# A change to a kernel

A Trainium2 kernel in Tile for eight cores. Each change is traced through the code before it is run; then its result is given, and at the end why.

## The reference

~~~python
import numpy as np
import jax
import jax.numpy as jnp
def _softmax(x, axis=-1):
    return jax.nn.softmax(x, axis=axis)
def _gelu(x):
    return jax.nn.gelu(x, approximate=True)
def _silu(x):
    return jax.nn.silu(x)
def _sigmoid(x):
    return jax.nn.sigmoid(x)
def _layernorm(x, axis=-1, eps=1e-5):
    m = jnp.mean(x, axis=axis, keepdims=True)
    v = jnp.var(x, axis=axis, keepdims=True)
    return (x - m) / jnp.sqrt(v + eps)
def _scatter_add(tgt, idx, src, axis=0):
    return tgt.at[idx].add(src)
def _segment_sum(src, seg, n):
    return jax.ops.segment_sum(src, seg, n)
kernel_name = 'mk_adj_resnorm_d2_adj_256_7b468e'
def setup_float32(seed: int = 0):
    np.random.seed(seed)
    _w = jnp.asarray
    def _rec_inputs():
        import jax
        import jax.numpy as jnp
        _gk = jax.random.key(0)
        x = -0.0002928 + 1 * jax.random.normal(jax.random.fold_in(_gk, 1), (16, 1024, 256), jnp.float32)
        _w = (1.0 + jnp.arange(1024, dtype=jnp.float32)) ** -0.5
        _w = _w / _w.mean()
        _pij = jnp.clip(0.0078125 * _w[:, None] * _w[None, :], 0.0, 1.0)
        _a = jax.random.uniform(jax.random.fold_in(_gk, 2), (1024, 1024)) < _pij
        _a = jnp.logical_or(_a, jnp.swapaxes(_a, -1, -2))
        _a = jnp.logical_or(_a, jnp.eye(1024, dtype=bool))
        _af = _a.astype(jnp.float32)
        _af = _af * jax.random.uniform(jax.random.fold_in(_gk, 3), (1024, 1024), jnp.float32, 0.05, 5.06092)
        adj = _af
        return x, adj
    x, adj = _rec_inputs()
    def _L0_gnn_setup():
        import jax, jax.numpy as jnp
        import numpy as np
        HEADS = 4
        key = jax.random.key(0)
        k1, k2, k3 = jax.random.split(key, 3)
        B, N, C = (16, 1024, 256)
        x = jax.random.normal(k1, (B, N, C), dtype=jnp.float32)
        para = jnp.ones((1, C, 32, 32), dtype=jnp.float32)
        adj = jax.random.normal(k2, (N, N), dtype=jnp.float32)
        kv_w = jax.random.normal(k3, (C, 2 * C), dtype=jnp.float32) * 0.02
        return {'x': x, 'para': para, 'adj': adj, 'kv_w': kv_w}
    _L0_gnn_all = _L0_gnn_setup()
    _L0_gnn_in = {k: v for k, v in _L0_gnn_all.items() if k in ('para', 'kv_w', )}
    del _L0_gnn_all
    def _L1_gnn_setup():
        import jax, jax.numpy as jnp
        import numpy as np
        EPS = 1e-05
        def _batchnorm(x, gamma, beta):
            mu = jnp.mean(x, axis=0)
            var = jnp.var(x, axis=0)
            return (x - mu) * jax.lax.rsqrt(var + EPS) * gamma + beta
        key = jax.random.key(0)
        ks = jax.random.split(key, 4)
        b, n, d, h, o = (32, 2048, 256, 512, 256)
        features = jax.random.normal(ks[0], (b, n, d), dtype=jnp.float32)
        A = jax.random.uniform(ks[1], (n, n), dtype=jnp.float32)
        lim1 = float(np.sqrt(6.0 / (d + h)))
        W1 = jax.random.uniform(ks[2], (h, d), minval=-lim1, maxval=lim1, dtype=jnp.float32)
        b1 = jnp.zeros((h,), jnp.float32)
        lim2 = float(np.sqrt(6.0 / (h + o)))
        W2 = jax.random.uniform(ks[3], (o, h), minval=-lim2, maxval=lim2, dtype=jnp.float32)
        b2 = jnp.zeros((o,), jnp.float32)
        g1 = jnp.ones((h,), jnp.float32)
        be1 = jnp.zeros((h,), jnp.float32)
        g2 = jnp.ones((o,), jnp.float32)
        be2 = jnp.zeros((o,), jnp.float32)
        return {'features': features, 'A': A, 'W1': W1, 'b1': b1, 'g1': g1, 'be1': be1, 'W2': W2, 'b2': b2, 'g2': g2, 'be2': be2}
    _L1_gnn_all = _L1_gnn_setup()
    _L1_gnn_in = {k: v for k, v in _L1_gnn_all.items() if k in ('W1', 'b1', 'g1', 'be1', 'W2', 'b2', 'g2', 'be2', )}
    del _L1_gnn_all
    return {
        "x": x,
        "adj": adj,
        "L0_gnn_para": _L0_gnn_in["para"],
        "L0_gnn_kv_w": _L0_gnn_in["kv_w"],
        "L1_gnn_W1": _L1_gnn_in["W1"],
        "L1_gnn_b1": _L1_gnn_in["b1"],
        "L1_gnn_g1": _L1_gnn_in["g1"],
        "L1_gnn_be1": _L1_gnn_in["be1"],
        "L1_gnn_W2": _L1_gnn_in["W2"],
        "L1_gnn_b2": _L1_gnn_in["b2"],
        "L1_gnn_g2": _L1_gnn_in["g2"],
        "L1_gnn_be2": _L1_gnn_in["be2"],
    }
def reference_float32(x, adj, L0_gnn_para, L0_gnn_kv_w, L1_gnn_W1, L1_gnn_b1, L1_gnn_g1, L1_gnn_be1, L1_gnn_W2, L1_gnn_b2, L1_gnn_g2, L1_gnn_be2):
    import jax
    import jax.numpy as jnp
    def _L0_gnn_ref(x, para, adj, kv_w):
        import jax, jax.numpy as jnp
        import numpy as np
        HEADS = 4
        B, N, C = x.shape
        h = HEADS
        hd = C // h
        fea = jnp.transpose(x, (0, 2, 1))
        c_adj = jnp.mean(fea, axis=1)
        diff = c_adj[:, None, :] - c_adj[:, :, None]
        A = jnp.abs(jnp.abs(jax.nn.sigmoid(diff) - 0.5) - 0.5) * 2.0
        A_s = (A + jnp.transpose(A, (0, 2, 1))) * 0.5
        Wg = adj[None, :, :] * A_s
        g = jnp.einsum('bcn,bnm->bcm', fea, Wg)
        g = jax.nn.relu(g * para.reshape(1, C, N))
        q = jnp.transpose(g, (0, 2, 1)).reshape(B, N, h, hd).transpose(0, 2, 1, 3)
        kv = (x @ kv_w).reshape(B, N, 2, h, hd).transpose(2, 0, 3, 1, 4)
        k, v = (kv[0], kv[1])
        scale = (1.0 + 1e-06) / (np.sqrt(hd) + 1e-06)
        attn = jax.nn.softmax(jnp.einsum('bhnd,bhmd->bhnm', q, k) * scale, axis=-1)
        out = jnp.einsum('bhnm,bhmd->bhnd', attn, v)
        return out.transpose(0, 2, 1, 3).reshape(B, N, C)
    def _L1_gnn_ref(features, A, W1, b1, g1, be1, W2, b2, g2, be2):
        import jax, jax.numpy as jnp
        import numpy as np
        EPS = 1e-05
        def _batchnorm(x, gamma, beta):
            mu = jnp.mean(x, axis=0)
            var = jnp.var(x, axis=0)
            return (x - mu) * jax.lax.rsqrt(var + EPS) * gamma + beta
        b, n, d = features.shape
        A_norm = A + jnp.eye(n, dtype=A.dtype)
        deg = jnp.sum(A_norm, axis=0) + jnp.sum(A_norm, axis=1) - jnp.diagonal(A_norm)
        dinv = jax.lax.rsqrt(deg)
        A_hat = A_norm * dinv[:, None] * dinv[None, :]
        agg = jnp.einsum('nm,bmd->bnd', A_hat, features)
        x = agg.reshape(-1, d)
        h = jax.nn.relu(_batchnorm(x @ W1.T + b1, g1, be1))
        out = h @ W2.T + b2
        out = _batchnorm(out, g2, be2)
        return out.reshape(b, n, -1)
    x = _layernorm(x + _L0_gnn_ref(x, L0_gnn_para, adj, L0_gnn_kv_w), axis=-1)
    x = _layernorm(x + _L1_gnn_ref(x, adj, L1_gnn_W1, L1_gnn_b1, L1_gnn_g1, L1_gnn_be1, L1_gnn_W2, L1_gnn_b2, L1_gnn_g2, L1_gnn_be2), axis=-1)
    return x
_drawn_inputs = setup_float32
def setup_float32(seed=0):
    import zlib
    import numpy as np
    out = dict(_drawn_inputs(seed))
    spreads = {'L0_gnn_para': (1.0, 0.2),
     'L1_gnn_b1': (0.0, 0.1),
     'L1_gnn_g1': (1.0, 0.2),
     'L1_gnn_be1': (0.0, 0.1),
     'L1_gnn_b2': (0.0, 0.1),
     'L1_gnn_g2': (1.0, 0.2),
     'L1_gnn_be2': (0.0, 0.1)}
    factors = {}
    for name, (base, spread) in spreads.items():
        noise = np.random.default_rng([zlib.crc32(name.encode()), seed]).standard_normal(out[name].shape)
        drawn = base * np.exp(spread * noise) if base else spread * noise
        out[name] = jnp.asarray(drawn.astype(out[name].dtype))
    for name, factor in factors.items():
        out[name] = (out[name] * factor).astype(out[name].dtype)
    return out
def setup_inputs():
    return {k: jnp.asarray(v).astype(jnp.bfloat16) for k, v in setup_float32(0).items()}
def reference(**inputs):
    out = reference_float32(**{k: v.astype(jnp.float32) for k, v in inputs.items()})
    return jax.tree.map(lambda v: v.astype(jnp.bfloat16), out)
~~~

## The kernel

This version passes the check below. Lines that stand in the diff are not repeated here, as marked.

~~~python
# ... lines 1 to 12 stand in the diff
NT = 8
C = 256
H = 512
HEADS = 4
HD = 64
# ... lines 18 to 25 stand in the diff
    para, kv_w = ins["L0_gnn_para"], ins["L0_gnn_kv_w"]
    W1, g1, be1 = ins["L1_gnn_W1"], ins["L1_gnn_g1"], ins["L1_gnn_be1"]
    W2, g2, be2 = ins["L1_gnn_W2"], ins["L1_gnn_g2"], ins["L1_gnn_be2"]
    out = outs[0]
    scale = float((1.0 + 1e-06) / (np.sqrt(HD) + 1e-06))
    with tc.sbuf_pool(name="const", bufs=1) as cp, \
         tc.sbuf_pool(name="work", bufs=2) as wp, \
         tc.sbuf_pool(name="pp", bufs=2) as pp, \
         tc.psum_pool(name="ps_s", bufs=2) as pss, \
# ... lines 35 to 78 stand in the diff
        dinvb = cp.tile([P, N], F32, name="dinvb")
        dinv = cp.tile([P, NT], F32, name="dinv")
        hstats = cp.tile([P, 4, 4, 6], F32, name="hstats")
        w1T = cp.tile([P, 2, H], BF, name="w1T")
        w2T = cp.tile([P, 4, C], BF, name="w2T")
        for b in range(NB):
            nc.gpsimd.memset(v[b][:, :, :, HD:HD + 1], 1.0)
        def gen_bf():
# ... lines 87 to 155 stand in the diff
            nc.vector.tensor_tensor(out=lo[:], in0=dinv[:], in1=hi[:], op=OP.subtract)
            hi32 = wp.tile([P, NT], F32, name="dhi32")
            nc.vector.tensor_copy(hi32[:], hi[:])
            for half in range(2):
                bc = gen()
# ... lines 161 to 266 stand in the diff
        snd1 = cp.tile([P, 2, 4], F32, name="snd1")
        msq = cp.tile([P, 4], F32, name="msq")
        nc.vector.tensor_copy(snd1[:, 0, :], mv1[:, :, 0])
        nc.vector.tensor_tensor(out=msq[:], in0=mv1[:, :, 0], in1=mv1[:, :, 0], op=OP.mult)
        nc.vector.tensor_tensor(out=snd1[:, 1, :], in0=msq[:], in1=mv1[:, :, 1], op=OP.add)
        rcv1 = cp.tile([P, 8, 8], F32, name="rcv1")
        with tc.collective(replica_groups=GROUPS, shared_outs=[rcv1[:]], sems=1) as cc:
# ... lines 274 to 374 stand in the diff
~~~

## The check

Each version is built for the chip and then run in the instruction-level simulator with its race detector on. The run must end, and the outputs must be finite and agree with the reference within bounds. A version can fail by a data race, a semaphore race, a deadlock, NaN or inf, wrong values, a read of memory that it has not written, or a refusal by the build. The simulator fills memory that was never written with NaN and refuses most reads of bytes that still belong to an earlier tile. Tile gives a tile its slot at its first write; tiles of one tag take their slots in the order in which the code first writes them, while other ready work may be reordered; a deadlock over slots is found when the kernel is built. The race detector takes semaphore waits and drains, with what follows from them, as order. Queue order serves between TensorE's matmuls and transposes, except in the row-tile case below; on another engine it does not order a compute instruction's write after an earlier compute instruction's read, whatever the distance. It also counts as data races, when nothing orders them, two engines on one PSUM bank and 32-partition quadrant, reads included; two matmuls from different row tiles of one tiling mode into one bank and quadrant; and two Pool instructions in which different Q7 cores both read or both write the same 16 partitions, the cores being counted from each operand's start partition. A wait on an engine's compute instruction covers its earlier compute instructions. Most reads of SBUF or PSUM bytes last written under another tensor's name are refused, padding included.

## Change 1, to the kernel above

~~~diff
--- before.py
+++ after.py
@@ -1,12 +1,18 @@
 import numpy as np
 import concourse.bass as bass
 from concourse import mybir
+from concourse.libnrt import (
+    PhysicalAddress,
+    get_dma_mask_from_physical,
+    logical_to_physical_core_id,
+)
 from concourse.masks import make_identity
 BF = mybir.dt.bfloat16
 F32 = mybir.dt.float32
 ACT = mybir.ActivationFunctionType
 OP = mybir.AluOpType
 AX = mybir.AxisListType
+ENG = mybir.EngineType
 P = 128
 NB = 2
 N = 1024
@@ -18,8 +24,23 @@
 EPS = 1e-5
 ROWS = 16 * 1024
 GROUPS = [list(range(8))]
+PIECES = [2, 2, 4, 4, 4]
 def input_shard_spec():
     return {"x": (("core_a", "core_b", "hbm"), None, None)}
+class Filler:
+    def __init__(self):
+        self.gens = []
+    def add(self, *gens):
+        self.gens.extend(gens)
+    def take(self, n):
+        while n > 0 and self.gens:
+            try:
+                next(self.gens[0])
+                n -= 1
+            except StopIteration:
+                self.gens.pop(0)
+    def drain(self):
+        self.take(10 ** 9)
 def kernel(tc, ins, outs):
     nc = tc.nc
     x, adj = ins["x"], ins["adj"]
@@ -35,44 +56,50 @@
          tc.psum_pool(name="ps_o", bufs=2) as pso, \
          tc.psum_pool(name="ps_g", bufs=2) as psg:
         xs = [cp.tile([P, NT, C], BF, name=f"xs{b}") for b in range(NB)]
-        for b in range(NB):
-            nc.sync.dma_start(out=xs[b][:], in_=x[b].rearrange("(t p) c -> p t c", p=P))
         kvw = cp.tile([P, 2, 512], BF, name="kvw")
+        adjs = cp.tile([P, NT, N], BF, name="adjs")
+        par = cp.tile([P, 2, N], BF, name="par")
+        w1 = cp.tile([P, 4, C], BF, name="w1")
+        w2 = cp.tile([P, 2, H], BF, name="w2")
+        gb1 = cp.tile([P, 2, 4], BF, name="gb1")
+        gb2 = cp.tile([P, 2, 2], BF, name="gb2")
+        def load_x(b, i, eng):
+            eng.dma_start(out=xs[b][:, 4 * i:4 * i + 4, :], in_=x[b, 512 * i:512 * i + 512, :].rearrange("(t p) c -> p t c", p=P))
+        def load_adj(i, eng):
+            eng.dma_start(out=adjs[:, 2 * i:2 * i + 2, :], in_=adj[256 * i:256 * i + 256, :].rearrange("(t p) c -> p t c", p=P))
+        load_x(0, 0, nc.sync)
+        load_x(0, 1, nc.scalar)
+        load_adj(0, nc.sync)
         nc.scalar.dma_start(out=kvw[:], in_=kv_w.rearrange("(t p) c -> p t c", p=P))
-        adjs = cp.tile([P, NT, N], BF, name="adjs")
-        for q in range(4):
-            nc.sync.dma_start(out=adjs[:, 2 * q:2 * q + 2, :], in_=adj[256 * q:256 * q + 256, :].rearrange("(t p) c -> p t c", p=P))
-        par = cp.tile([P, 2, N], BF, name="par")
-        nc.scalar.dma_start(out=par[:], in_=para[0].rearrange("(t p) a b -> p t (a b)", p=P))
-        w1 = cp.tile([P, 4, C], BF, name="w1")
-        nc.scalar.dma_start(out=w1[:], in_=W1.rearrange("(t p) c -> p t c", p=P))
-        w2 = cp.tile([P, 2, H], BF, name="w2")
-        nc.scalar.dma_start(out=w2[:], in_=W2.rearrange("(t p) c -> p t c", p=P))
-        gb1 = cp.tile([P, 2, 4], BF, name="gb1")
+        load_adj(1, nc.sync)
+        load_x(1, 0, nc.sync)
+        load_x(1, 1, nc.sync)
+        load_adj(2, nc.sync)
+        load_adj(3, nc.sync)
+        nc.sync.dma_start(out=par[:], in_=para[0].rearrange("(t p) a b -> p t (a b)", p=P))
+        nc.sync.dma_start(out=w1[:], in_=W1.rearrange("(t p) c -> p t c", p=P))
+        nc.sync.dma_start(out=w2[:], in_=W2.rearrange("(t p) c -> p t c", p=P))
         nc.gpsimd.dma_start(out=gb1[:, 0, :], in_=g1.rearrange("(t p) -> p t", p=P))
         nc.gpsimd.dma_start(out=gb1[:, 1, :], in_=be1.rearrange("(t p) -> p t", p=P))
-        g2r = cp.tile([P, C], BF, name="g2r")
-        nc.gpsimd.dma_start(out=g2r[:], in_=g2[:].partition_broadcast(P))
-        be2r = cp.tile([P, C], BF, name="be2r")
-        nc.gpsimd.dma_start(out=be2r[:], in_=be2[:].partition_broadcast(P))
+        nc.gpsimd.dma_start(out=gb2[:, 0, :], in_=g2.rearrange("(t p) -> p t", p=P))
+        nc.gpsimd.dma_start(out=gb2[:, 1, :], in_=be2.rearrange("(t p) -> p t", p=P))
         ident = cp.tile([P, P], BF, name="ident")
         make_identity(nc, ident[:])
         cmean = cp.tile([P, P], BF, name="cmean")
         nc.vector.memset(cmean[:], 1.0 / C)
         ones = cp.tile([P, P], BF, name="ones")
         nc.vector.memset(ones[:], 1.0)
-        ones8 = cp.tile([8, P], F32, name="ones8")
-        nc.vector.memset(ones8[:], 1.0)
         mhalf = cp.tile([P, 8], F32, name="mhalf")
         nc.vector.memset(mhalf[:], -0.5)
+        epst = cp.tile([P, 1], F32, name="epst")
+        nc.vector.memset(epst[:], EPS)
         xT = [cp.tile([P, 2, N], BF, name=f"xT{b}") for b in range(NB)]
         kT = [cp.tile([P, 2, N], BF, name=f"kT{b}") for b in range(NB)]
         qT = [cp.tile([P, 2, N], BF, name=f"qT{b}") for b in range(NB)]
         v = [cp.tile([P, NT, HEADS, HD + 1], BF, name=f"v{b}") for b in range(NB)]
         wg = [cp.tile([P, NT, N], BF, name=f"wg{b}") for b in range(NB)]
         adjT = cp.tile([P, NT, N], BF, name="adjT")
-        at = [cp.tile([P, NT, C], BF, name=f"at{b}") for b in range(NB)]
-        x1 = at
+        x1 = [cp.tile([P, NT, C], BF, name=f"x1{b}") for b in range(NB)]
         x1s = [xT[b][:].rearrange("p a (t c) -> p (a t) c", c=C) for b in range(NB)]
         agT = kT
         hT = [wg[0][:, 4 * b:4 * b + 4, :] for b in range(NB)]
@@ -87,69 +114,85 @@
             return psg.tile([P, N], BF, name="genb", tag="gen")
         def gen():
             return psg.tile([P, 512], F32, name="gen", tag="gen")
-        def prep_x(b):
+        def copy_of(eng):
+            return eng.copy if eng is nc.scalar else eng.tensor_copy
+        def prep_x(b, engs):
             for ct in range(2):
                 t = gen_bf()
                 for nt in range(NT):
                     nc.tensor.transpose(t[:, nt * P:(nt + 1) * P], xs[b][:, nt, ct * P:(ct + 1) * P], ident[:])
-                nc.vector.tensor_copy(xT[b][:, ct, :], t[:])
-        def prep_wg(b):
-            cmp_ = pss.tile([P, 2, 512], F32, name="cm", tag="s")
+                copy_of(engs[ct])(xT[b][:, ct, :], t[:])
+        def prep_mean(b):
+            cm = wp.tile([P, N], F32, name="cm_sb")
             for q in range(2):
-                for ct in range(2):
-                    nc.tensor.matmul(cmp_[:, q, :], lhsT=cmean[:], rhs=xT[b][:, ct, q * 512:(q + 1) * 512], start=(ct == 0), stop=(ct == 1))
+                t = gen()
+                for ct in range(2):
+                    nc.tensor.matmul(t[:], lhsT=cmean[:], rhs=xT[b][:, ct, q * 512:(q + 1) * 512], start=(ct == 0), stop=(ct == 1))
+                nc.vector.tensor_copy(cm[:, q * 512:(q + 1) * 512], t[:])
             cnp = gen()
             for nt in range(NT):
                 for ct in range(2):
                     nc.tensor.matmul(cnp[:, nt:nt + 1], lhsT=xT[b][:, ct, nt * P:(nt + 1) * P], rhs=cmean[:, 0:1], start=(ct == 0), stop=(ct == 1))
-            cm = wp.tile([P, N], F32, name="cm_sb")
-            nc.vector.tensor_copy(cm[:].rearrange("p (a f) -> p a f", a=2), cmp_[:])
             cn = wp.tile([P, NT], F32, name="cn")
             nc.vector.tensor_scalar(out=cn[:], in0=cnp[:, 0:NT], scalar1=-0.5, scalar2=None, op0=OP.mult)
+            return cm, cn
+        def prep_wg(b, cm, cn, pool_tiles):
             for nt in range(NT):
-                th = wp.tile([P, N], BF, name="th")
+                th = wp.tile([P, N], BF, name="th", bufs=3)
                 nc.scalar.activation(th[:], cm[:], ACT.Tanh, bias=cn[:, nt:nt + 1], scale=0.5)
-                u = th
                 ti = th[:].bitcast(mybir.dt.uint16)
                 nc.vector.tensor_scalar(out=ti, in0=ti, scalar1=0x7FFF, scalar2=None, op0=OP.bitwise_and)
-                nc.vector.tensor_scalar(out=u[:], in0=th[:], scalar1=1.0, scalar2=None, op0=OP.subtract)
-                eng = nc.vector if b == 0 else nc.gpsimd
-                eng.tensor_tensor(out=wg[b][:, nt, :], in0=u[:], in1=adjs[:, nt, :], op=OP.mult)
-        def kv(b):
+                nc.vector.tensor_scalar(out=th[:], in0=th[:], scalar1=1.0, scalar2=None, op0=OP.subtract)
+                eng = nc.gpsimd if nt in pool_tiles else nc.vector
+                eng.tensor_tensor(out=wg[b][:, nt, :], in0=th[:], in1=adjs[:, nt, :], op=OP.mult)
+        def k_proj(b, eng):
             for ct in range(2):
                 for q in range(2):
                     t = gen()
                     for k in range(2):
                         nc.tensor.matmul(t[:], lhsT=kvw[:, k, ct * P:(ct + 1) * P], rhs=xT[b][:, k, q * 512:(q + 1) * 512], start=(k == 0), stop=(k == 1))
-                    nc.scalar.copy(kT[b][:, ct, q * 512:(q + 1) * 512], t[:])
+                        yield
+                    copy_of(eng)(kT[b][:, ct, q * 512:(q + 1) * 512], t[:])
+        def v_proj(b, eng):
             for n2 in range(NT // 2):
                 t = gen()
                 for j in range(2):
                     nt = 2 * n2 + j
                     for k in range(2):
                         nc.tensor.matmul(t[:, j * 256:(j + 1) * 256], lhsT=xT[b][:, k, nt * P:(nt + 1) * P], rhs=kvw[:, k, 256:512], start=(k == 0), stop=(k == 1))
-                nc.vector.tensor_copy(v[b][:, 2 * n2:2 * n2 + 2, :, 0:HD], t[:].rearrange("p (j h d) -> p j h d", j=2, h=HEADS))
-        def prep_adj():
+                    yield
+                copy_of(eng)(v[b][:, 2 * n2:2 * n2 + 2, :, 0:HD], t[:].rearrange("p (j h d) -> p j h d", j=2, h=HEADS))
+        fold = cp.tile([P, 4, 512], F32, name="fold")
+        rs = cp.tile([P, 2, NT], F32, name="rs")
+        def fold_rows(src, i, hf):
+            ts = slice(4 * hf, 4 * hf + 4)
+            nc.gpsimd.tensor_tensor(out=fold[:], in0=src[:, ts, 0:512], in1=src[:, ts, 512:1024], op=OP.add)
+            for w in (256, 128, 64):
+                nc.gpsimd.tensor_tensor(out=fold[:, :, 0:w], in0=fold[:, :, 0:w], in1=fold[:, :, w:2 * w], op=OP.add)
+            nc.vector.tensor_reduce(out=rs[:, i, ts], in_=fold[:, :, 0:64], axis=AX.X, op=OP.add)
+        def prep_adj(engs):
             for mt in range(NT):
                 t = gen_bf()
                 for nt in range(NT):
                     nc.tensor.transpose(t[:, nt * P:(nt + 1) * P], adjs[:, nt, mt * P:(mt + 1) * P], ident[:])
-                nc.scalar.copy(adjT[:, mt, :], t[:])
-                nc.gpsimd.tensor_tensor(out=adjT[:, mt, mt * P:(mt + 1) * P], in0=adjT[:, mt, mt * P:(mt + 1) * P], in1=ident[:], op=OP.add)
+                    if nt % 4 == 3:
+                        yield
+                copy_of(engs[mt % len(engs)])(adjT[:, mt, :], t[:])
+            fold_rows(adjT, 1, 0)
+            fold_rows(adjT, 1, 1)
+            for mt in range(NT):
+                dg = adjT[:, mt, mt * P:(mt + 1) * P]
+                nc.gpsimd.tensor_tensor(out=dg, in0=dg, in1=ident[:], op=OP.add)
         def prep_deg():
-            dg = gen()
-            for jt in range(NT):
-                for k in range(NT):
-                    nc.tensor.matmul(dg[:, jt:jt + 1], lhsT=adjT[:, k, jt * P:(jt + 1) * P], rhs=ones[:, 0:1], start=(k == 0), stop=False)
-                for k in range(NT):
-                    nc.tensor.matmul(dg[:, jt:jt + 1], lhsT=adjs[:, k, jt * P:(jt + 1) * P], rhs=ones[:, 0:1], start=False, stop=(k == NT - 1))
             dd = wp.tile([P, NT], F32, name="dd")
             junk = wp.tile([P, P], BF, name="junk")
             for t in range(NT):
                 nc.vector.scalar_tensor_tensor(out=junk[:], in0=adjs[:, t, t * P:(t + 1) * P], scalar=1.0, in1=ident[:], op0=OP.mult, op1=OP.mult, accum_out=dd[:, t:t + 1])
-            dsum = wp.tile([P, NT], F32, name="dsum")
-            nc.vector.tensor_tensor(out=dsum[:], in0=dg[:, 0:NT], in1=dd[:], op=OP.subtract)
-            nc.gpsimd.tensor_tensor(out=dinv[:], in0=dsum[:], in1=mhalf[:, 0:NT], op=OP.pow)
+            ds = wp.tile([P, NT], F32, name="dsum")
+            nc.vector.tensor_tensor(out=ds[:], in0=rs[:, 0, :], in1=dd[:], op=OP.subtract)
+            ds2 = wp.tile([P, NT], F32, name="dsum2")
+            nc.vector.scalar_tensor_tensor(out=ds2[:], in0=ds[:], scalar=1.0, in1=rs[:, 1, :], op0=OP.add, op1=OP.add)
+            nc.gpsimd.tensor_tensor(out=dinv[:], in0=ds2[:], in1=mhalf[:, 0:NT], op=OP.pow)
             hi = wp.tile([P, NT], BF, name="dhi")
             nc.vector.tensor_copy(hi[:], dinv[:])
             lo = wp.tile([P, NT], F32, name="dlo")
@@ -161,106 +204,140 @@
                 for j in range(4):
                     t = half * 4 + j
                     for part, src in ((0, hi32), (1, lo)):
-                        dia = wp.tile([P, P], BF, name="dia")
+                        dia = wp.tile([P, P], BF, name="dia", bufs=4)
                         nc.vector.tensor_scalar(out=dia[:], in0=ident[:], scalar1=src[:, t:t + 1], scalar2=None, op0=OP.mult)
                         nc.tensor.matmul(bc[:, j * P:(j + 1) * P], lhsT=ones[:], rhs=dia[:], start=(part == 0), stop=(part == 1))
+                    yield
                 nc.vector.tensor_copy(dinvb[:, half * 512:(half + 1) * 512], bc[:])
         def prep_w():
             for kt in range(2):
                 t = gen_bf()
                 for ot in range(4):
                     nc.tensor.transpose(t[:, ot * P:(ot + 1) * P], w1[:, ot, kt * P:(kt + 1) * P], ident[:])
+                yield
                 nc.vector.tensor_copy(w1T[:, kt, :], t[:, 0:H])
             t = gen_bf()
             for ot in range(4):
                 for ct in range(2):
                     nc.tensor.transpose(t[:, ot * C + ct * P:ot * C + (ct + 1) * P], w2[:, ct, ot * P:(ot + 1) * P], ident[:])
+                if ot % 2:
+                    yield
             nc.vector.tensor_copy(w2T[:], t[:].rearrange("p (o c) -> p o c", o=4))
-        npar = par
-        nc.vector.tensor_scalar(out=npar[:], in0=par[:], scalar1=-1.0, scalar2=None, op0=OP.mult)
-        def g(b):
-            for ct in range(2):
-                for q in range(2):
+        def q_out(b, ct, q, t):
+            sl = qT[b][:, ct, q * 512:(q + 1) * 512]
+            gp = wp.tile([P, 512], BF, name="gp")
+            nc.vector.tensor_tensor(out=gp[:], in0=t, in1=par[:, ct, q * 512:(q + 1) * 512], op=OP.mult)
+            nc.vector.tensor_scalar(out=sl, in0=gp[:], scalar1=-1.0, scalar2=0.0, op0=OP.mult, op1=OP.max)
+        def g_first(b):
+            ts = [pss.tile([P, 2, 512], F32, name="s", tag="s") for ct in range(2)]
+            for k in range(NT):
+                for ct in range(2):
+                    for q in range(2):
+                        nc.tensor.matmul(ts[ct][:, q, :], lhsT=xs[b][:, k, ct * P:(ct + 1) * P], rhs=wg[b][:, k, q * 512:(q + 1) * 512], start=(k == 0), stop=(k == NT - 1))
+            for q in range(2):
+                for ct in range(2):
+                    q_out(b, ct, q, ts[ct][:, q, :])
+        def g_fill(b):
+            for q in range(2):
+                for ct in range(2):
                     t = gen()
                     for k in range(NT):
                         nc.tensor.matmul(t[:], lhsT=xs[b][:, k, ct * P:(ct + 1) * P], rhs=wg[b][:, k, q * 512:(q + 1) * 512], start=(k == 0), stop=(k == NT - 1))
-                    sl = qT[b][:, ct, q * 512:(q + 1) * 512]
-                    gp = wp.tile([P, 512], BF, name="gp")
-                    nc.vector.tensor_tensor(out=gp[:], in0=t[:], in1=npar[:, ct, q * 512:(q + 1) * 512], op=OP.mult)
-                    nc.vector.tensor_scalar(out=sl, in0=gp[:], scalar1=0.0, scalar2=None, op0=OP.max)
-        def attn(b, q, ct):
-            p = pp.tile([P, NT, 2, 512], BF, name="p")
-            for kt in range(NT):
-                s = pss.tile([P, 2, 512], F32, name="s", tag="s")
-                for hh in range(2):
-                    nc.tensor.matmul(s[:, hh, :], lhsT=kT[b][hh * HD:(hh + 1) * HD, ct, kt * P:(kt + 1) * P],
-                                     rhs=qT[b][hh * HD:(hh + 1) * HD, ct, q * 512:(q + 1) * 512], start=True, stop=True)
-                nc.scalar.activation(p[:, kt, :, :], s[:], ACT.Exp, scale=scale)
+                        yield
+                    q_out(b, ct, q, t[:])
+        def pv_pieces(b, q, ct, p):
             for hh in range(2):
                 h = 2 * ct + hh
                 o = pso.tile([P, 4, HD + 1], F32, name="o")
                 for qt in range(4):
                     for kt in range(NT):
                         nc.tensor.matmul(o[:, qt, :], lhsT=p[:, kt, hh, qt * P:(qt + 1) * P], rhs=v[b][:, kt, h, :], start=(kt == 0), stop=(kt == NT - 1))
+                    if qt < 3:
+                        yield
                 rc = wp.tile([P, 4, 1], F32, name="rc")
                 nc.vector.reciprocal(rc[:], o[:, :, HD:HD + 1])
-                nc.vector.tensor_tensor(out=at[b][:, q * 4:(q + 1) * 4, h * HD:(h + 1) * HD], in0=o[:, :, 0:HD], in1=rc[:].to_broadcast([P, 4, HD]), op=OP.mult)
-        def rstd_pool(var_ap, w, tag):
-            ve = wp.tile([P, w], F32, name="ve" + tag)
-            nc.vector.tensor_scalar(out=ve[:], in0=var_ap, scalar1=EPS, scalar2=None, op0=OP.add)
-            r = wp.tile([P, w], F32, name="rs" + tag)
-            nc.gpsimd.tensor_tensor(out=r[:], in0=ve[:], in1=mhalf[:, 0:w], op=OP.pow)
-            return r
-        def ln1(b):
-            nc.vector.tensor_tensor(out=at[b][:], in0=at[b][:], in1=xs[b][:], op=OP.add)
-            st = wp.tile([P, NT, 6], F32, name="st")
-            mv = wp.tile([P, NT, 2], F32, name="mv")
-            for t in range(NT):
-                nc.vector.bn_stats(st[:, t, :], at[b][:, t, :])
-            for t in range(NT):
+                nc.vector.tensor_tensor(out=x1[b][:, q * 4:(q + 1) * 4, h * HD:(h + 1) * HD], in0=o[:, :, 0:HD], in1=rc[:].to_broadcast([P, 4, HD]), op=OP.mult)
+                if ct == 1 and hh == 1:
+                    ln1(b, q)
+                    if (b, q) != (0, 0):
+                        scale_x1(b, q)
+                yield
+        def ln1(b, q):
+            ts = slice(4 * q, 4 * q + 4)
+            a = x1[b]
+            nc.vector.tensor_tensor(out=a[:, ts, :], in0=a[:, ts, :], in1=xs[b][:, ts, :], op=OP.add)
+            st = wp.tile([P, 4, 6], F32, name="st")
+            mv = wp.tile([P, 4, 2], F32, name="mv")
+            for t in range(4):
+                nc.vector.bn_stats(st[:, t, :], a[:, 4 * q + t, :])
+            for t in range(4):
                 nc.vector.bn_aggr(mv[:, t, :], st[:, t, :])
-            r = rstd_pool(mv[:, :, 1], NT, "l")
-            for t in range(NT):
-                nc.vector.tensor_scalar(out=x1[b][:, t, :], in0=at[b][:, t, :], scalar1=mv[:, t, 0:1], scalar2=r[:, t:t + 1], op0=OP.subtract, op1=OP.mult)
-                nc.vector.tensor_scalar(out=x1s[b][:, t, :], in0=x1[b][:, t, :], scalar1=dinv[:, t:t + 1], scalar2=None, op0=OP.mult)
+            ve = wp.tile([P, 4], F32, name="ve")
+            nc.vector.tensor_scalar(out=ve[:], in0=mv[:, :, 1], scalar1=EPS, scalar2=None, op0=OP.add)
+            r = wp.tile([P, 4], F32, name="rl")
+            nc.gpsimd.tensor_tensor(out=r[:], in0=ve[:], in1=mhalf[:, 0:4], op=OP.pow)
+            for t in range(4):
+                tt = 4 * q + t
+                nc.vector.tensor_scalar(out=a[:, tt, :], in0=a[:, tt, :], scalar1=mv[:, t, 0:1], scalar2=r[:, t:t + 1], op0=OP.subtract, op1=OP.mult)
+        def scale_x1(b, q):
+            for tt in range(4 * q, 4 * q + 4):
+                nc.vector.tensor_scalar(out=x1s[b][:, tt, :], in0=x1[b][:, tt, :], scalar1=dinv[:, tt:tt + 1], scalar2=None, op0=OP.mult)
         def agg(b, q):
             sl = slice(q * 512, (q + 1) * 512)
             for dt in range(2):
                 t = gen()
                 for k in range(NT):
                     nc.tensor.matmul(t[:], lhsT=x1s[b][:, k, dt * P:(dt + 1) * P], rhs=adjT[:, k, sl], start=(k == 0), stop=(k == NT - 1))
+                    yield
                 nc.vector.tensor_tensor(out=agT[b][:, dt, sl], in0=t[:], in1=dinvb[:, sl], op=OP.mult)
+        def lin1(b, q):
+            sl = slice(q * 512, (q + 1) * 512)
             for ot in range(4):
                 t = gen()
                 for k in range(2):
                     nc.tensor.matmul(t[:], lhsT=w1T[:, k, ot * P:(ot + 1) * P], rhs=agT[b][:, k, sl], start=(k == 0), stop=(k == 1))
+                    yield
                 nc.scalar.copy(hT[b][:, ot, sl], t[:])
-                nc.vector.bn_stats(hstats[:, ot, b * 2 + q, :], t[:])
-        prep_x(0)
-        prep_wg(0)
-        kv(0)
-        prep_x(1)
-        prep_wg(1)
-        g(0)
-        attn(0, 0, 0)
-        kv(1)
-        attn(0, 0, 1)
-        prep_adj()
-        prep_w()
-        attn(0, 1, 0)
-        prep_deg()
-        g(1)
-        attn(0, 1, 1)
-        ln1(0)
-        attn(1, 0, 0)
-        agg(0, 0)
-        attn(1, 0, 1)
-        agg(0, 1)
-        attn(1, 1, 0)
-        attn(1, 1, 1)
-        ln1(1)
-        agg(1, 0)
-        agg(1, 1)
+                nc.vector.bn_stats(hstats[:, ot, b * 2 + q, :], hT[b][:, ot, sl])
+        with tc.manual_schedule(engines={ENG.PE}):
+            fill = Filler()
+            prep_x(0, [nc.vector, nc.scalar])
+            cm0, cn0 = prep_mean(0)
+            prep_wg(0, cm0, cn0, (2, 5))
+            fill.add(k_proj(0, nc.scalar))
+            fill.drain()
+            prep_x(1, [nc.scalar, nc.scalar])
+            cm1, cn1 = prep_mean(1)
+            fold_rows(adjs, 0, 0)
+            fold_rows(adjs, 0, 1)
+            prep_wg(1, cm1, cn1, range(8))
+            g_first(0)
+            fill.add(v_proj(0, nc.scalar))
+            fill.drain()
+            fill.add(k_proj(1, nc.scalar), v_proj(1, nc.vector), prep_adj([nc.vector, nc.scalar]), prep_w(), g_fill(1), prep_deg())
+            units = [(b, q, ct) for b in range(NB) for q in range(2) for ct in range(2)]
+            prev = None
+            for u, (b, q, ct) in enumerate(units):
+                if u == 4:
+                    fill.drain()
+                    scale_x1(0, 0)
+                    fill.add(agg(0, 0), agg(0, 1))
+                p = pp.tile([P, NT, 2, 512], BF, name="p")
+                for kt in range(NT):
+                    s = pss.tile([P, 2, 512], F32, name="s", tag="s")
+                    for hh in range(2):
+                        nc.tensor.matmul(s[:, hh, :], lhsT=kT[b][hh * HD:(hh + 1) * HD, ct, kt * P:(kt + 1) * P],
+                                         rhs=qT[b][hh * HD:(hh + 1) * HD, ct, q * 512:(q + 1) * 512], start=True, stop=True)
+                    nc.scalar.activation(p[:, kt, :, :], s[:], ACT.Exp, scale=scale)
+                    if prev is not None:
+                        next(prev)
+                    fill.take(2 if u < 4 or kt % 2 else 1)
+                prev = pv_pieces(b, q, ct, p)
+            fill.drain()
+            for _ in prev:
+                pass
+            fill.add(lin1(0, 0), lin1(0, 1), agg(1, 0), lin1(1, 0), agg(1, 1), lin1(1, 1))
+            fill.drain()
         mv1 = cp.tile([P, 4, 2], F32, name="mv1")
         for ot in range(4):
             nc.vector.bn_aggr(mv1[:, ot, :], hstats[:, ot, :, :])
@@ -274,101 +351,118 @@
             (recv,) = cc.sems
             inc = cc.remote_dma_broadcast_einops(rcv1[:], snd1[:].rearrange("p a b -> p (a b)"), remote_sem=recv, repeat="R p f -> S p R f")
             cc.wait_inc(recv, inc, acquire=[rcv1[:]])
-        tot1 = cp.tile([P, 8], F32, name="tot1")
-        nc.vector.tensor_reduce(out=tot1[:], in_=rcv1[:].rearrange("p r f -> p f r"), axis=AX.X, op=OP.add)
-        mom1 = cp.tile([P, 8], F32, name="mom1")
-        nc.vector.tensor_scalar(out=mom1[:], in0=tot1[:], scalar1=0.125, scalar2=None, op0=OP.mult)
-        m2 = cp.tile([P, 4], F32, name="m2")
-        nc.vector.tensor_tensor(out=m2[:], in0=mom1[:, 0:4], in1=mom1[:, 0:4], op=OP.mult)
-        var1 = cp.tile([P, 4], F32, name="var1")
-        nc.vector.tensor_tensor(out=var1[:], in0=mom1[:, 4:8], in1=m2[:], op=OP.subtract)
-        sd1 = cp.tile([P, 4], F32, name="sd1")
-        epst = cp.tile([P, 1], F32, name="epst")
-        nc.vector.memset(epst[:], EPS)
-        nc.scalar.activation(sd1[:], var1[:], ACT.Sqrt, bias=epst[:])
-        rs1 = cp.tile([P, 4], F32, name="rs1")
-        nc.vector.reciprocal(rs1[:], sd1[:])
-        sc1 = cp.tile([P, 4], F32, name="sc1")
-        nc.vector.tensor_tensor(out=sc1[:], in0=rs1[:], in1=gb1[:, 0, :], op=OP.mult)
-        ms1 = cp.tile([P, 4], F32, name="ms1")
-        nc.vector.tensor_tensor(out=ms1[:], in0=mom1[:, 0:4], in1=sc1[:], op=OP.mult)
-        nb1 = cp.tile([P, 4], F32, name="nb1")
-        nc.vector.tensor_tensor(out=nb1[:], in0=ms1[:], in1=gb1[:, 1, :], op=OP.subtract)
+        def moments(name, rcv, w, norm, gamma, beta, neg):
+            tot = cp.tile([P, 2 * w], F32, name="tot" + name)
+            nc.vector.tensor_reduce(out=tot[:], in_=rcv[:].rearrange("p r f -> p f r"), axis=AX.X, op=OP.add)
+            mom = cp.tile([P, 2 * w], F32, name="mom" + name)
+            nc.vector.tensor_scalar(out=mom[:], in0=tot[:], scalar1=norm, scalar2=None, op0=OP.mult)
+            m2 = cp.tile([P, w], F32, name="m2" + name)
+            nc.vector.tensor_tensor(out=m2[:], in0=mom[:, 0:w], in1=mom[:, 0:w], op=OP.mult)
+            var = cp.tile([P, w], F32, name="var" + name)
+            nc.vector.tensor_tensor(out=var[:], in0=mom[:, w:2 * w], in1=m2[:], op=OP.subtract)
+            sd = cp.tile([P, w], F32, name="sd" + name)
+            nc.scalar.activation(sd[:], var[:], ACT.Sqrt, bias=epst[:])
+            rs_ = cp.tile([P, w], F32, name="rs" + name)
+            nc.vector.reciprocal(rs_[:], sd[:])
+            sc = cp.tile([P, w], F32, name="sc" + name)
+            nc.vector.tensor_tensor(out=sc[:], in0=rs_[:], in1=gamma, op=OP.mult)
+            ms = cp.tile([P, w], F32, name="ms" + name)
+            nc.vector.tensor_tensor(out=ms[:], in0=mom[:, 0:w], in1=sc[:], op=OP.mult)
+            sh = cp.tile([P, w], F32, name="sh" + name)
+            a, b_ = (ms[:], beta) if neg else (beta, ms[:])
+            nc.vector.tensor_tensor(out=sh[:], in0=a, in1=b_, op=OP.subtract)
+            return sc, sh
+        sc1, nb1 = moments("1", rcv1, 4, 0.125, gb1[:, 0, :], gb1[:, 1, :], True)
         o2t = pp.tile([P, 2 * NT, 2, C], BF, name="p")
         o2 = [o2t[:, b * NT:(b + 1) * NT] for b in range(NB)]
-        acc = pss.tile([1, 512], F32, name="acc", tag="s")
-        for b in range(NB):
-            for q in range(2):
-                sl = slice(q * 512, (q + 1) * 512)
-                for ot in range(4):
-                    nc.vector.tensor_scalar(out=hT[b][:, ot, sl], in0=hT[b][:, ot, sl], scalar1=sc1[:, ot:ot + 1], scalar2=nb1[:, ot:ot + 1], op0=OP.mult, op1=OP.max)
-                for n2 in range(2):
-                    t = gen()
-                    for j in range(2):
-                        nt = q * 4 + n2 * 2 + j
-                        for ot in range(4):
-                            nc.tensor.matmul(t[:, j * C:(j + 1) * C], lhsT=hT[b][:, ot, nt * P:(nt + 1) * P], rhs=w2T[:, ot, :], start=(ot == 0), stop=(ot == 3))
-                    nt = q * 4 + n2 * 2
-                    tv = t[:].rearrange("p (j c) -> p j c", j=2)
-                    nc.scalar.copy(o2[b][:, nt:nt + 2, 0, :], tv)
-                    nc.vector.tensor_tensor(out=o2[b][:, nt:nt + 2, 1, :], in0=o2[b][:, nt:nt + 2, 0, :], in1=o2[b][:, nt:nt + 2, 0, :], op=OP.mult)
-                    for j in range(2):
-                        i = b * NT + nt + j
-                        nc.tensor.matmul(acc[:], lhsT=ones[:, 0:1], rhs=o2[b][:, nt + j, :, :].rearrange("p a c -> p (a c)"), start=(i == 0), stop=(i == 15))
-        snd2 = cp.tile([1, 512], F32, name="snd2")
+        acc = pso.tile([P, 4], F32, name="acc", tag="o")
+        with tc.manual_schedule(engines={ENG.PE}):
+            pend = []
+            def sums(i):
+                b, nt = divmod(i, NT)
+                for a in range(2):
+                    for ct in range(2):
+                        nc.tensor.matmul(acc[:, a * 2 + ct:a * 2 + ct + 1], lhsT=o2[b][:, nt, a, ct * P:(ct + 1) * P], rhs=ones[:, 0:1], start=(i + a + ct == 0), stop=(i + a + ct == 17))
+            for b in range(NB):
+                for q in range(2):
+                    sl = slice(q * 512, (q + 1) * 512)
+                    for ot in range(4):
+                        nc.vector.tensor_scalar(out=hT[b][:, ot, sl], in0=hT[b][:, ot, sl], scalar1=sc1[:, ot:ot + 1], scalar2=nb1[:, ot:ot + 1], op0=OP.mult, op1=OP.max)
+                    for n2 in range(2):
+                        t = gen()
+                        for j in range(2):
+                            nt = q * 4 + n2 * 2 + j
+                            for ot in range(4):
+                                nc.tensor.matmul(t[:, j * C:(j + 1) * C], lhsT=hT[b][:, ot, nt * P:(nt + 1) * P], rhs=w2T[:, ot, :], start=(ot == 0), stop=(ot == 3))
+                        nt = q * 4 + n2 * 2
+                        nc.scalar.copy(o2[b][:, nt:nt + 2, 0, :], t[:].rearrange("p (j c) -> p j c", j=2))
+                        nc.vector.tensor_tensor(out=o2[b][:, nt:nt + 2, 1, :], in0=o2[b][:, nt:nt + 2, 0, :], in1=o2[b][:, nt:nt + 2, 0, :], op=OP.mult)
+                        pend.append((b * NT + nt, b * NT + nt + 1))
+                        if len(pend) > 2:
+                            for i in pend.pop(0):
+                                sums(i)
+            for pr in pend:
+                for i in pr:
+                    sums(i)
+        snd2 = cp.tile([P, 4], F32, name="snd2")
         nc.vector.tensor_copy(snd2[:], acc[:])
-        rcv2 = cp.tile([8, 512], F32, name="rcv2")
+        rcv2 = cp.tile([P, 8, 4], F32, name="rcv2")
         with tc.collective(replica_groups=GROUPS, shared_outs=[rcv2[:]], sems=1) as cc:
             (recv,) = cc.sems
-            inc = cc.remote_dma_broadcast_einops(rcv2[:], snd2[:], remote_sem=recv, repeat="R p f -> S (R p) f")
+            inc = cc.remote_dma_broadcast_einops(rcv2[:], snd2[:], remote_sem=recv, repeat="R p f -> S p R f")
             cc.wait_inc(recv, inc, acquire=[rcv2[:]])
-        tot2 = gen()
-        nc.tensor.matmul(tot2[:], lhsT=ones8[:], rhs=rcv2[:], start=True, stop=True)
-        mom2 = cp.tile([P, 2, C], F32, name="mom2")
-        nc.vector.tensor_scalar(out=mom2[:].rearrange("p a c -> p (a c)"), in0=tot2[:], scalar1=1.0 / ROWS, scalar2=None, op0=OP.mult)
-        mm = cp.tile([P, C], F32, name="mm")
-        nc.vector.tensor_tensor(out=mm[:], in0=mom2[:, 0, :], in1=mom2[:, 0, :], op=OP.mult)
-        var2 = cp.tile([P, C], F32, name="var2")
-        nc.vector.tensor_tensor(out=var2[:], in0=mom2[:, 1, :], in1=mm[:], op=OP.subtract)
-        sd2 = cp.tile([P, C], F32, name="sd2")
-        nc.scalar.activation(sd2[:], var2[:], ACT.Sqrt, bias=epst[:])
-        rs2 = cp.tile([P, C], F32, name="rs2")
-        nc.vector.reciprocal(rs2[:], sd2[:])
-        sc2 = cp.tile([P, C], BF, name="sc2")
-        nc.vector.tensor_tensor(out=sc2[:], in0=rs2[:], in1=g2r[:], op=OP.mult)
-        ms2 = cp.tile([P, C], F32, name="ms2")
-        nc.vector.tensor_tensor(out=ms2[:], in0=mom2[:, 0, :], in1=sc2[:], op=OP.mult)
-        sh2 = cp.tile([P, C], BF, name="sh2")
-        nc.vector.tensor_tensor(out=sh2[:], in0=be2r[:], in1=ms2[:], op=OP.subtract)
+        sc2, sh2 = moments("2", rcv2, 2, 1.0 / ROWS, gb2[:, 0, :], gb2[:, 1, :], False)
+        rows_ps = gen()
+        for i, src in enumerate((sc2, sh2)):
+            for ct in range(2):
+                dia = wp.tile([P, P], BF, name="dia", bufs=4)
+                nc.vector.tensor_scalar(out=dia[:], in0=ident[:], scalar1=src[:, ct:ct + 1], scalar2=None, op0=OP.mult)
+                nc.tensor.matmul(rows_ps[:, (2 * i + ct) * P:(2 * i + ct + 1) * P], lhsT=ones[:], rhs=dia[:], start=True, stop=True)
+        rows = cp.tile([P, 2, C], BF, name="rows")
+        nc.vector.tensor_copy(rows[:], rows_ps[:].rearrange("p (a c) -> p a c", a=2))
         ev3 = pp.tile([P, NT, N], BF, name="p")
         every = [wg[1], adjs, adjT, ev3]
-        ov = out.rearrange("(r b) (q t p) c -> b q p r t c", b=NB, q=2, p=P)
-        for b in range(NB):
-            for q in range(2):
-                ts = slice(q * 4, q * 4 + 4)
+        ov = out.rearrange("(r b) (t p) c -> p r b t c", b=NB, p=P)
+        i0 = 0
+        cc_ctx = tc.collective(replica_groups=GROUPS, shared_outs=[e[:] for e in every], sems=len(PIECES))
+        with cc_ctx as cc:
+            for k, w in enumerate(PIECES):
+                b, t0 = divmod(i0, NT)
+                ts = slice(t0, t0 + w)
                 z = wp.tile([P, 4, C], BF, name="z")
                 z2 = wp.tile([P, 4, C], BF, name="z2")
                 y = wp.tile([P, 4, C], BF, name="y")
-                nc.vector.tensor_tensor(out=z[:], in0=o2[b][:, ts, 0, :], in1=sc2[:].unsqueeze(1).to_broadcast([P, 4, C]), op=OP.mult)
-                nc.vector.tensor_tensor(out=z2[:], in0=x1[b][:, ts, :], in1=sh2[:].unsqueeze(1).to_broadcast([P, 4, C]), op=OP.add)
-                nc.vector.tensor_tensor(out=z[:], in0=z[:], in1=z2[:], op=OP.add)
+                nc.vector.tensor_tensor(out=z[:, 0:w], in0=o2[b][:, ts, 0, :], in1=rows[:, 0, :].unsqueeze(1).to_broadcast([P, w, C]), op=OP.mult)
+                nc.vector.tensor_tensor(out=z2[:, 0:w], in0=x1[b][:, ts, :], in1=rows[:, 1, :].unsqueeze(1).to_broadcast([P, w, C]), op=OP.add)
+                nc.vector.tensor_tensor(out=z[:, 0:w], in0=z[:, 0:w], in1=z2[:, 0:w], op=OP.add)
                 st = wp.tile([P, 4, 6], F32, name="st2")
                 mv = wp.tile([P, 4, 2], F32, name="mv2")
-                for t in range(4):
+                for t in range(w):
                     nc.vector.bn_stats(st[:, t, :], z[:, t, :])
-                for t in range(4):
+                for t in range(w):
                     nc.vector.bn_aggr(mv[:, t, :], st[:, t, :])
                 sd = wp.tile([P, 4], F32, name="sdf")
-                nc.scalar.activation(sd[:], mv[:, :, 1], ACT.Sqrt, bias=epst[:])
+                nc.scalar.activation(sd[:, 0:w], mv[:, 0:w, 1], ACT.Sqrt, bias=epst[:])
                 r = wp.tile([P, 4], F32, name="rf")
-                nc.vector.reciprocal(r[:], sd[:])
-                for t in range(4):
+                nc.vector.reciprocal(r[:, 0:w], sd[:, 0:w])
+                for t in range(w):
                     nc.vector.tensor_scalar(out=y[:, t, :], in0=z[:, t, :], scalar1=mv[:, t, 0:1], scalar2=r[:, t:t + 1], op0=OP.subtract, op1=OP.mult)
-                ev = every[b * 2 + q][:].rearrange("p r (t c) -> p r t c", t=4)
-                with tc.collective(replica_groups=GROUPS, shared_outs=[ev], sems=1) as cc:
-                    (recv,) = cc.sems
-                    inc = cc.remote_dma_broadcast_einops(every[b * 2 + q][:], y[:].rearrange("p t c -> p (t c)"), remote_sem=recv, repeat="R p f -> S p R f")
-                    cc.wait_inc(recv, inc, acquire=[ev])
-                for r2 in range(8):
-                    eng = nc.sync if r2 % 2 == 0 else nc.scalar
-                    eng.dma_start(out=ov[b, q][:, r2], in_=ev[:, r2])
+                buf, off = (every[0], i0 * C) if k < 2 else (every[k - 1], 0)
+                dst = buf[:, :, off:off + w * C]
+                yf = y[:, 0:w, :].rearrange("p t c -> p (t c)")
+                for arm in tc.SwitchCoreId([ENG.Pool, ENG.SP], n=512):
+                    base = arm.logical - arm.logical % 8
+                    phys = [logical_to_physical_core_id(base + r, arm.node_id_4) for r in range(8)]
+                    masks = [get_dma_mask_from_physical(phys[r], phys[0]) for r in range(8)]
+                    if arm.logical % 8 == 0:
+                        if k == 0:
+                            cc.wait_entry_barrier(synchronizes=[])
+                        nc.sync.dma_start(out=ov[:, 0, b, ts], in_=y[:, 0:w, :])
+                        cc.wait_inc(cc.sems[k], sum(bin(m).count("1") for m in masks[1:]), acquire=[dst])
+                        for r_ in range(1, 8):
+                            nc.sync.dma_start(out=ov[:, r_, b, ts], in_=dst[:, r_].rearrange("p (t c) -> p t c", t=w))
+                    else:
+                        to = PhysicalAddress.from_phys(phys[0])
+                        cc.remote_dma(buf[:, arm.logical % 8, off:off + w * C], yf, remote_sem=cc.sems[k], pid=to.pnc, routing_id=to.rid,
+                                      dma_engine_mask=masks[arm.logical % 8])
+                i0 += w
~~~

### Trace

1. The diff in order, without judgement:
   - Imports, `ENG`, `PIECES = [2, 2, 4, 4, 4]` and a `Filler` that advances its first generator only.
   - Loads are split and reordered; `gb2` replaces `g2r`/`be2r`; `epst` moves up; `x1` gets its own tiles in place of `at`.
   - `prep_*`, `k_proj`, `v_proj` become generators on tag "gen"; degree sums come from `fold`/`rs`.
   - `q_out`, `g_first` (tag "s"), `g_fill`, `pv_pieces` (tag "o"); `ln1` per half; `scale_x1` writes `x1s` (a view of `xT`); `agg` and `lin1` yield.
   - TensorE order is fixed by `manual_schedule`.
   - `moments`, `acc` as [P, 4] on tag "o", `rcv2` as [P, 8, 4], `rows`.
   - One final collective with five semaphores gathers at core 0 of each group.

2. Loads. `load_x(b, i)` covers tiles 4i to 4i+3 from rows 512i; i = 0, 1 cover 8 tiles. `load_adj` i = 0..3 covers tiles 0..7. `gb2` has both columns written. All closed.

3. PSUM banks: "s" is 2 × 4096 bytes = 4 banks, "o" 2 banks, "gen" 2 banks, in all 8. `acc` at 16 bytes fits an "o" slot.

4. SBUF bytes per partition. The const pool: large tiles xs 8192, kvw 2048, adjs 16384, par 4096, w1 2048, w2 1024, xT/kT/qT 24576, v 8320, wg 32768, adjT 16384, x1 8192, dinvb 4096, w1T/w2T 4096, fold 8192, rows 1024, and about 2030 of small ones: near 143470. Work: cm_sb 8192, th 6144, gp 2048, z/z2/y 12288, dia 1024, junk 512, small about 1100: near 31300. pp: 32768. The total is near 207540 against about 208 KiB usable (the Trainium skill, SBUF). About 5.3 KiB remains, which holds ordinary padding of the small tiles.

5. Degrees. Does `fold` lose half the columns? It adds 0:512 to 512:1024, then widths 256, 128, 64, then reduces 64 columns. `rs[:, 0]` holds row sums of adj, `rs[:, 1]` row sums of adjT before the identity is added. `ds2` = rows − diagonal + 1 + columns. With A_norm = A + I: (rows+1)+(cols+1)−(d+1) = rows+cols−d+1. Equal.

6. Sign of q. wg = (|tanh|−1)·adj is negative; `q_out` multiplies by par, then by −1 with max 0. Right.

7. Pieces of P·V. Does `next(prev)` run out, or leave work behind? Per hh there are 3 yields for qt 0..2 and one after the `x1` write: 4, so 8 for both. Unit u calls it 8 times, kt 0..7. The eighth call executes everything including `ln1` and `scale_x1`, and stops at the last yield. No StopIteration. The "p" slots: unit u−2's readers all end in unit u−1, before unit u's first Exp. No cycle over two slots. `g_first` holds two "s" tiles at once, which equals the two slots.

8. `x1s` overlays `xT`. Units are 0:(0,0,0), 1:(0,0,1), 2:(0,1,0), 3:(0,1,1), 4:(1,0,0). At u == 4: `fill.drain()`, `scale_x1(0, 0)`, then `fill.add(agg(0, 0), agg(0, 1))`. `dinv` is written by the drained `prep_deg`. `scale_x1(0, 0)` writes `x1s[0]` tiles 0..3 only. Who writes tiles 4..7? `pv_pieces` of unit 3 does, through `if (b, q) != (0, 0): scale_x1(b, q)`, at its eighth `next`. During u = 4 `prev` is exactly unit 3's generator, so that is at kt = 7.

9. When does `agg(0, 0)` read tiles 4..7? Its loop is `for k in range(NT)` over `lhsT=x1s[b][:, k, ...]`, one matmul per yield. `fill.take(2 if u < 4 or kt % 2 else 1)` gives at u = 4: kt0 k=0; kt1 k=1,2; kt2 k=3; kt3 k=4,5; kt4 k=6; kt5 k=7 and then dt=1, k=0; kt6 k=1; kt7, after `next(prev)`, k=2,3. So for dt = 0 the matmuls k = 4..7 are issued at kt 3 to 5, ahead in the code of the `scale_x1(0, 1)` at kt 7.

10. Could dependency tracking repair this? Tile derives order from the code's accesses: a read earlier in the code sees the earlier writer, and the later write waits for the read. The TensorE order is moreover fixed as written. What those bytes hold: `x1s` is "p a (t c) -> p (a t) c", t = 4, so tiles 4..7 are `xT[0][:, 1, :]`, transposed input for channels 128 to 255. They were written by `prep_x(0, ...)` under the same tensor: finite, initialised, no refusal and no race.

11. Size of the fault. `agT[0][:, 0, 0:512]` takes half its contraction from unrelated values of order 1 in place of x1·dinv, which is well below 1 for degrees of tens. That covers 128 of 256 feature channels for 512 nodes of batch entry 0 on every core. `lin1(0, 0)` mixes those channels into all 512 hidden ones, `hstats` carries them into the shared moments, and the normalised branch has order 1 against the residual. Bounds for rounding would not admit it. For dt = 1, k = 4..7 come in u = 5, after the write, and `agg(0, 1)` is right. `agg(1, ...)` comes after the last `prev` is exhausted, also right.

12. `acc`. Starts at i+a+ct = 0, only the first matmul; the stop at 17 is i=15, a=1, ct=1. The Trainium skill, PSUM, says the first flag clears the bank's bits, after which the other columns' first writes overwrite. Right.

13. Final gather. PIECES sum to 16; i0 = 0, 2, 4, 8, 12 gives b, t0 = (0,0), (0,2), (0,4), (1,0), (1,4). Buffers: k = 0, 1 share `every[0]` at offsets 0 and 512, widths 512 each; k = 2, 3, 4 take `every[1..3]` whole. Disjoint. Each piece has its own semaphore, and the wait is the sum of the seven senders' mask bits. The internals of `remote_dma` and `SwitchCoreId` are not printed; nothing printed contradicts the counts.

14. Weighing. The early read of `x1s[0]` tiles 4..7 follows from the code order alone, so it holds on every schedule and yields finite numbers. A refusal or race in the unprinted collective parts is only possible. The forecast is a run that ends with finite but wrong outputs.

Verdict before the run: it gives wrong values (chance of passing: 5 in 100).

### Result

The version gave wrong values.

~~~text
AssertionError: relative error 5.894913e-01 > 2e-2
assert 0.5894912882237116 < 0.02
~~~

## Trying a fix

Steps 8 to 11 found this fault. The relative error of 5.894913e-01 against 2e-2 fits `agg(0, 0)` contracting unscaled `xT[0]`, then `hstats` spreading it. The repair must queue both `agg` generators after unit 3's `scale_x1(0, 1)`. The start of u == 5 is the first unit boundary there.

~~~diff
--- before.py
+++ after.py
@@ -322,4 +322,5 @@
                     fill.drain()
                     scale_x1(0, 0)
+                if u == 5:
                     fill.add(agg(0, 0), agg(0, 1))
                 p = pp.tile([P, NT, 2, 512], BF, name="p")
~~~

Unit 3's eighth `next(prev)` runs at u = 4, kt = 7, so all eight tiles of `x1s[0]` are written before the first `agg` matmul. Units 5 to 7 take 12 steps each, 36 against 32 matmuls, and `fill.drain()` covers any rest. `kT[0]` has no score reader left, and no tile or semaphore count changes. The remaining risk is a second numerical fault behind the large error, or one in the final gather. Chance of passing: 88 in 100.

The patched version passed the check.

The pass confirms that queuing `agg(0, 0)` and `agg(0, 1)` at `u == 5` removes the wrong values, and that the large error hid no second fault that the check sees; the patched version was not run on a chip. The patch cures the fault, since every tile of `x1s[0]` is now written before its first `agg` read. It gives up the `agg` matmuls between unit 4's score matmuls, where the filler is now empty.

## Why change 1 failed

Tile takes its order from the code: a read sees the writer that precedes it in program order, and a writer that comes later only waits for the read. Before the change, `ln1(0)` stood ahead of `agg(0, 0)` and wrote all eight tiles of `x1s[0]`. The change split that work by halves and left the second half to a generator still running in unit 4. Nothing was reported at the read, because `x1s[0]` is a view of `xT[0]`: the bytes were written, under the same tensor name, and ordered. A chip running this instruction order would also compute wrong values.

The trace in hindsight. The forecast was right. Steps 8 and 9 decided it, and their counts recompute. The result bears out step 11's judgement that the error exceeds the bounds. Two side steps are false, and the verdict does not rest on them. Step 1 calls all of `prep_*` generators, but `prep_x`, `prep_mean` and `prep_wg` have no `yield` and run when called. Step 4 counts `w2` as 1024 bytes, but `[P, 2, H]` in bf16 takes 2048, so about 4.3 KiB remains, not 5.3. Step 13 left the unprinted `remote_dma` and `SwitchCoreId` open, and step 4's "ordinary padding" was not totalled. The patched version keeps those lines, which settles both doubts for the check only.

To carry over. When work is moved into a filler queue interleaved with the generator that produces its operand, count the trips and check that every tile in the consumer's loop is written earlier in code order, above all where the operand overlays an older tensor whose bytes are already written.
